# A change to a kernel

A Trainium2 kernel in raw Bass. Each change is traced through the code before it is run; then its result is given, and at the end why.

## The kernel

This version passes the check below. Parts that the changes do not touch are left out, as marked.

~~~python
from contextlib import ExitStack
import numpy as np
import concourse.bass as bass
from concourse import mybir
F32 = mybir.dt.float32
I32 = mybir.dt.int32
BF16 = mybir.dt.bfloat16
U16 = mybir.dt.uint16
ALU = mybir.AluOpType
ACT = mybir.ActivationFunctionType
N = 6250
E = 100000
D = 160
BN = 123
NB = 51
NPAD = BN * NB
LAST = N - (NB - 1) * BN
EC = 782
EPAD = 128 * EC
NOKEY = NPAD - 1
G = 4
GE = 128 * G
NG = 252
ROWS = EPAD + GE
RA, RB = 36, 72
CHA, CHB = 34, 16
NCHA = EC // CHA
SB0, SB1 = 102, 144
SBU = (2, 0, 2, 0)
NT0 = 49
SLOOP = NT0 * sum(SBU)
assert SB0 + 2 * SLOOP + 2 * SB1 == EC and EC % CHA == 0
BLK, LAG = 4, 10
ND2, KT2 = 13, 3
NBK = -(-NB // BLK)
def chunks(c0, n):
    return [(c, min(CHB, c0 + n - c)) for c in range(c0, c0 + n, CHB)]
BCH = [chunks(0, SB0), chunks(SB0 + SLOOP, SB1), chunks(SB0 + 2 * SLOOP + SB1, SB1)]
BL0 = [SB0, SB0 + SLOOP + SB1]
MAGIC = 12582912.0
C_S, C_X = float(np.sin(np.pi / 8)), float(np.cos(np.pi / 8))
R3 = float(np.sqrt(3.0))
LAYERS = [
# ... lines 44 to 48 left out
YC, SRCC, LOCC = 30, 34, 35
SHC, DSTC, LOCB, POSC = 64, 69, 70, 71
_INS = [
# ... lines 52 to 60 left out
def program(nc, A, out):
    ctx = ExitStack()
    with ctx:
        def sb(name, shape, dt=F32):
            return ctx.enter_context(nc.sbuf_tensor(name, shape, dt))
        def sem(name):
            return ctx.enter_context(nc.semaphore(name))
        TA = nc.dram_tensor("TA", (ROWS, RA), F32).ap()
        TB = nc.dram_tensor("TB", (ROWS, RB), F32).ap()
        PB = nc.dram_tensor("PB", (EPAD, RB - 64), F32).ap()
        HT = nc.dram_tensor("HT", (NPAD, D), F32).ap()
        SC = nc.dram_tensor("SC", (NPAD, 192), F32).ap()
        X = sb("X", [BN, NB, D])
        ACC = sb("ACC", [128, NB * 4 * BN])
        WK = sb("WK", [128, 11736])
        NP = WK[:, 8704:11736]
        PS = ctx.enter_context(nc.psum_tensor("PS", [128, 4096], F32))
        ident = sb("ident", [128, 128])
# ... lines 79 to 81 left out
        SA, SCC = sb("SA", [BN, NB]), sb("SCC", [BN, NB])
        STT = sb("STT", [BN, NB, 6])
        MV = sb("MV", [BN, NB, 2])
        VE, RS, NM = sb("VE", [BN, NB]), sb("RS", [BN, NB]), sb("NM", [BN, NB])
        ANG, KK, SN, CS = sb("ANG", [BN, NB]), sb("KK", [BN, NB]), sb("SN", [BN, NB]), sb("CS", [BN, NB])
        TI = [sb("TIA", [64, 256], I32), sb("TIB", [64, 256], I32)]
        BKO = [sb("BKOA", [128, 256]), sb("BKOB", [128, 256])]
        NIF = sb("NIF", [1, 1])
        NI = [sb("NIA", [1, 1], I32), sb("NIB", [1, 1], I32)]
        FLG = sb("FLG", [1, 1], I32)
        WS = [sb("WS0", [64, 128]), sb("WS1", [128, 128]), sb("WS2", [64, 160]), sb("WS3", [64, 128])]
        KV = [sb("KV0", [96, 192]), sb("KV1", [96, 2, 192]), sb("KV2", [96, 192]), sb("KV3", [96, 192])]
        F1 = [sb(f"F1_{l}", [p["kf"], p["hid"]]) for l, p in enumerate(LAYERS)]
        F2 = [sb(f"F2_{l}", [p["hid"], p["wn"]]) for l, p in enumerate(LAYERS)]
        OS = [ACC[0:96, 24000 + o:24000 + o + n] for o, n in ((0, 64), (64, 128), (192, 96), (288, 64))]
        OV = [ACC[0:p, 24352 + o:24352 + o + n] for o, n, p in ((0, 32, 96), (32, 64, 96), (96, 32, 128), (128, 32, 96))]
        OS[1], OV[1] = (t.rearrange("p (a n) -> p a n", a=2) for t in (OS[1], OV[1]))
        WO = [sb(f"WO{l}", [p["ch"], p["nch"], (160, 320, 192, 160)[l]]) for l, p in enumerate(LAYERS)]
        L3W = sb("L3W", [96, 1])
        ZERO = sb("ZERO", [128, 1])
        RSC = sb("RSC", [128, 2])
        def wk(a, n, p=128):
            return WK[0:p, a:a + n]
# ... lines 105 to 110 left out
        PX = ACC[:, 0:EC * (RB - 64)].rearrange("p (c f) -> p c f", f=RB - 64)
# ... lines 112 to 114 left out
        kf, bq, cum, pos = (ACC[:, tb0 + i * EC:tb0 + (i + 1) * EC] for i in range(4))
        bb = ACC[:, tb0 + 4 * EC:tb0 + 4 * EC + 391].bitcast(BF16)
        z16 = ACC[:, tb0 + 4 * EC + 391:tb0 + 4 * EC + 782].bitcast(BF16)
        LT, ONE = NP[:, 0:128], NP[:, 128:256]
        CNT, INC, OFF = (NP[:, 256 + i * NB:256 + (i + 1) * NB] for i in range(3))
        CF = NP[:, 410:411]
        GI, CMP, BASF = NP[:, 640:896], NP[0:NB, 896:1152], NP[:, 1152:1408]
        GRP, DD, DDB, NGF = NP[0:NB, 411:412], NP[0:NB, 412:413], NP[0:NB, 1408:1536], NP[0:1, 413:414]
        ICC = NP[0:NB, 414:415]
        at = 0
        def take(n, p=128):
            nonlocal at
            v = WK[0:p, at:at + n]
            at += n
            return v
        TT = [take(G * RB) for _ in range(4)]
        GB = [take(G * D).rearrange("p (t f) -> p t f", t=G) for _ in range(2)]
        ET = [take(GE) for _ in range(2)]
        HH = [take(GE) for _ in range(2)]
        OH = [take(G * BN).rearrange("p (t f) -> p t f", t=G) for _ in range(2)]
        MS = [take(G * 480) for _ in range(2)]
# ... lines 136 to 138 left out
        tt_ = [take(G * 64).rearrange("p (t f) -> p t f", t=G) for _ in range(1)] * 2
        tp = [take(G * 96).rearrange("p (t c f) -> p t c f", t=G, c=3) for _ in range(1)] * 2
        tw = take(G * 160).rearrange("p (t c f) -> p t c f", t=G, c=5)
        tx = take(G * 96).rearrange("p (t c f) -> p t c f", t=G, c=3)
        assert at <= 11736, at
        SL = [tw.rearrange("p t c f -> p (t c f)")[:, i * 2 * RB:(i + 1) * 2 * RB] for i in range(4)]
        stageM = [WK[:, 5464 + i * CHB * RB:5464 + (i + 1) * CHB * RB] for i in range(2)]
        h = [NP[0:BN, i * 160:(i + 1) * 160] for i in range(4)]
        hT = [NP[:, 640 + i * 384:1024 + i * 384].rearrange("p (a n) -> p a n", a=3) for i in range(2)]
        EV = [NP[0:BN, 1408 + i * 352:1760 + i * 352] for i in range(2)]
        SK = [NP[0:BN, 2112 + i * 192:2304 + i * 192] for i in range(2)]
        OUTB = WK[0:BN, 0:NB * D].rearrange("p (j d) -> p j d", j=NB)
        SB = 10
        SK3 = [WK[0:BN, NB * D + i * SB * D:NB * D + (i + 1) * SB * D].rearrange("p (j d) -> p j d", j=SB) for i in range(2)]
        OO = [WK[0:BN, 2432 + i * 192:2624 + i * 192] for i in range(2)]
        SG = [WK[0:BN, 2816 + i * 96:2912 + i * 96] for i in range(2)]
        FP = [WK[0:BN, 3008 + i * 160:3168 + i * 160] for i in range(2)]
        hz = [WK[0:BN, 3328 + i * 320:3648 + i * 320] for i in range(2)]
        RW = [NP[0:96, 1856 + i * 96:1952 + i * 96] for i in range(4)]
        RWT = [NP[0:96, 2368 + i * 96:2464 + i * 96] for i in range(4)]
        RW3s, RW3v = NP[0:96, 2880:2944], NP[0:96, 2944:2976]
        def bank(i, n=512, p=128):
            return PS[0:p, i * 512:i * 512 + n]
        psW = [PS[:, i * 1024:(i + 1) * 1024].rearrange("p (t f) -> p t f", t=G) for i in range(2)]
        psH, psT = bank(4), bank(5)
        psA = [bank(6), bank(7)]
        psN = [bank(0), bank(1)]
        psO = [bank(i) for i in (2, 3, 0, 1)]
        psC = [bank(4), bank(5)]
# ... lines 168 to 170 left out
        s_d, s_a, s_p = sem("s_d"), sem("s_a"), sem("s_p")
# ... lines 172 to 181 left out
        s_h, s_tp, s_ht, s_po, s_ev, s_xn = (sem(n) for n in ("s_h", "s_tp", "s_ht", "s_po", "s_ev", "s_xn"))
        s_hd = [[sem(f"s_hd{l}{i}") for i in range(2)] for l in range(4)]
        s_oo, s_xo, s_wz, s_wo, s_pa, s_ox, s_tl = (sem(n) for n in ("s_oo", "s_xo", "s_wz", "s_wo", "s_pa", "s_ox", "s_tl"))
# ... lines 185 to 190 left out
        class Edge:
            def __init__(self, l):
                self.L = [sem(f"e{l}_L{i}") for i in range(4)]
                self.G = [sem(f"e{l}_G{i}") for i in range(2)]
                self.T, self.E, self.F1, self.S, self.F2, self.M, self.A, self.V, self.D, self.N = (
                    sem(f"e{l}_{n}") for n in ("T", "E", "F1", "S", "F2", "M", "A", "V", "D", "N"))
        EG = [Edge(l) for l in range(4)]
        block = ctx.enter_context(nc.Block())
        NKEYS = 2
        loads = []
        def kron(l, a, col, W):
            t = KV[l][:, a, :] if l == 1 else KV[l][:, :]
            for c in range(3):
                loads.append((t[32 * c:32 * c + 32, col + 32 * c:col + 32 * c + 32], W))
# ... lines 205 to 227 left out
        places = []
# ... lines 229 to 241 left out
        def ended(lo, t):
            j = t - 1 if lo == 2 else t
            return j // BLK if 0 <= j < NB and (j % BLK == BLK - 1 or j == NB - 1) else None
        def htile(l, j):
            return slice(j * BN, (j + 1) * BN)
        @block.sync
        def _(eng):
# ... lines 249 to 265 left out
            for c in range(0, EC, CHA):
                if k >= 2:
                    eng.wait_ge(s_free, k - 1)
                eng.dma_start(stage[k % 2][:, 0:CHA * RA], v[:, c * RA:(c + CHA) * RA]).then_inc(s_stg[k % 2], 16)
                k += 1
            eng.wait_ge(s_tb, 1)
            eng.dma_start(PB.rearrange("(p c) f -> p (c f)", p=128), ACC[:, 0:EC * (RB - 64)]).then_inc(s_px, 16)
            eng.wait_ge(s_px, 16)
            ev = A["eb"].rearrange("(p c) f -> p c f", p=128)
            pv = PB.rearrange("(p c) f -> p c f", p=128)
            def rows_b(t, c, m, sm):
                st = t[:, 0:m * RB].rearrange("p (c f) -> p c f", f=RB)
                eng.dma_start(st[:, :, 0:64], ev[:, c:c + m, :] if isinstance(c, int) else ev[:, bass.ds(c, m), :])\
                   .then_inc(sm, 16)
                eng.dma_start(st[:, :, 64:RB], pv[:, c:c + m, :] if isinstance(c, int) else pv[:, bass.ds(c, m), :])\
                   .then_inc(sm, 16)
# ... lines 282 to 287 left out
            for d, o in places:
                eng.dma_start(d, o).then_inc(s_wo, 16)
            def put(j):
                eng.wait_ge(s_xo, NB * 3 + j + 1)
                r = BN if j < NB - 1 else LAST
                eng.dma_start(out[j * BN:j * BN + r, :], X[0:r, j, :]).then_inc(s_out, 16)
            for l, p in enumerate(LAYERS):
                e, b = EG[l], 0 if p["t"] == "A" else 1
                R, T = (RA, TA) if b == 0 else (RB, TB)
# ... lines 297 to 303 left out
                n = eng.value_load(NI[b][0:1, 0:1], min_val=NT0 + 1, max_val=NG // 4 - 1)
                def load(i, u):
                    eng.wait_ge(e.M, i * 4 + (u + 1))
                    if l == 2:
                        eng.wait_ge(e.N, i * 4 + (u + 1))
                    r = eng.value_load(TI[b][32:33, bass.ds(i * 4 + (u + 1), 1)], min_val=0, max_val=EPAD)
                    eng.dma_start(TT[u][:, 0:G * R], T[bass.ds(r, GE), :].rearrange("(p t) f -> p (t f)", t=G))\
                       .then_inc(e.L[u], 16)
                if l < 2:
                    def slot(i, u):
                        if not isinstance(i, int) or l:
                            eng.wait_ge(s_bs[u], i * (16 * SBU[u]) + 16 * SBU[u] * NT0 * l)
                            eng.sem_inc(s_sp, 1)
                        rows_b(SL[u], i * sum(SBU) + (BL0[l] + sum(SBU[:u])), SBU[u], s_bl[u])
                    for u in range(4):
                        load(0, u)
                    eng.wait_ge(s_xn, NB * (l + 1))
                    for i in range(2):
                        eng.wait_ge(s_hd[l][i], 16 * (NB - NB // 2 if i == 0 else NB // 2))
                    for u in (0, 2):
                        slot(0, u)
# ... lines 325 to 387 left out
            def fill(st, sl):
                eng.tensor_copy(st[:, :, SRCC:SRCC + 1].bitcast(I32), keyB[:, sl].unsqueeze(2)).then_inc(s_prep, 1)
                eng.tensor_scalar(st[:, :, LOCC:LOCC + 1], keyA[:, sl].unsqueeze(2), 1.0, None, ALU.add).then_inc(s_prep, 1)
            def place(T, ps, st, sm):
                for q in range(st.shape[1]):
                    eng.indirect_dma_start(out=T[:, :], out_offset=bass.IndirectOffsetOnAxis(ap=ps(q), axis=0),
                                           in_=st[:, q, :], in_offset=None).then_inc(sm, 16)
# ... lines 395 to 456 left out
                def gather(i, u):
                    idx = TT[u][:, 0:G * R].rearrange("p (t f) -> p t f", t=G)
                    eng.wait_ge(e.L[u], i * 16 + 16)
                    eng.wait_ge(e.M, i * 4 + (u + 3))
                    eng.sem_inc(s_go, 1)
                    for t in range(G):
                        eng.indirect_dma_start(
                            out=GB[u % 2][:, t, :], out_offset=None, in_=HT[:, :],
                            in_offset=bass.IndirectOffsetOnAxis(ap=idx[:, t, vc:vc + 1].bitcast(I32), axis=0))\
                           .then_inc(e.G[u % 2], 16)
                def scatter(i, u):
                    r = SBU[u]
                    st = SL[u][:, 0:r * RB].rearrange("p (c f) -> p c f", f=RB)
                    eng.wait_ge(s_bl[u], i * 32 + (32 * NT0 * l + 32))
                    eng.sem_inc(s_go, 1)
                    place(TB, lambda q: st[:, q, POSC:POSC + 1].bitcast(I32), st, s_bs[u])
# ... lines 473 to 482 left out
        def _(eng):
# ... lines 484 to 508 left out
            def phase(lo, ln):
# ... lines 510 to 564 left out
                if lo is not None:
                    eng.wait_ge(s_wo, 16 * len(places))
                if lo == 3:
                    for j in range(NB):
# ... lines 569 to 583 left out
            for l, p in enumerate(LAYERS):
# ... lines 585 to 588 left out
                R = RA if b == 0 else RB
                eng.wait_ge(s_xn, base + NB)
                eng.wait_ge(s_ev, base + NB)
                eng.wait_ge(s_bk, NKEYS)
                n = eng.value_load(NI[b][0:1, 0:1], min_val=NT0 + 1, max_val=NG // 4 - 1)
                def edge_t(i, u, d):
                    u2, c = (u + d) % 4, (u + d) // 4
                    ef = TT[u2][:, 0:G * R].rearrange("p (t f) -> p t f", t=G)
                    eng.wait_ge(e.L[u2], i * 16 + (16 * c + 16))
                    if not (isinstance(i, int) and i * 4 + u + d == 0):
                        eng.wait_ge(e.E, i * 4 + (u + d))
                    eng.sem_inc(s_pe, 1)
                    for t in range(G):
                        m = eng.transpose(psT[0:kf_, t * 128:(t + 1) * 128], ef[:, t, p["c0"]:p["c0"] + kf_], ident[:, :])
                    m.then_inc(e.T, 1)
                def edge_f1(i, u, d):
                    q = (u + d) % 2
                    eng.wait_ge(e.E, i * 4 + (u + d + 1))
                    if not (isinstance(i, int) and i * 4 + u + d == 0):
                        eng.wait_ge(e.S, i * 4 + (u + d))
                    eng.sem_inc(s_pe, 1)
                    eng.matmul(psH[0:hid, :], F1[l][:, :], ET[q][0:kf_, :], start=True, stop=True).then_inc(e.F1, 1)
                def edge_f2(i, u, d):
                    q = (u + d) % 2
                    eng.wait_ge(e.S, i * 4 + (u + d + 1))
                    eng.wait_ge(e.M, i * 4 + (u + d + 3))
                    for t in range(G):
                        m = eng.matmul(psW[q][:, t, 0:wn], HH[q][0:hid, t * 128:(t + 1) * 128], F2[l][:, :],
                                       start=True, stop=True)
                    m.then_inc(e.F2, 1)
                def edge_a(i, u):
                    q = u % 2
                    ms = MS[q][:, 0:G * nm].rearrange("p (t f) -> p t f", t=G)
                    eng.wait_ge(e.M, i * 4 + (u + 5))
                    if l == 2:
                        eng.wait_ge(e.N, i * 4 + (u + 5))
                    eng.wait_ge(e.V, i * 4 + (u + 1))
                    for k in range(nch):
                        for t in range(G):
                            m = eng.matmul(psA[q][0:ch, k * BN:(k + 1) * BN], ms[:, t, k * ch:(k + 1) * ch], OH[q][:, t, :],
                                           start=(t == 0), stop=(t == G - 1))
                    m.then_inc(e.A, 1)
                edge_t(0, 0, 0)
                edge_t(0, 0, 1)
                edge_t(0, 0, 2)
                edge_f1(0, 0, 0)
                edge_f1(0, 0, 1)
                edge_f2(0, 0, 0)
                eng.wait_ge(s_az, l + 1)
                eng.matmul(psA[1][0:ch, 0:nch * BN], ACC[0:1, 0:ch], ACC[0:1, 0:nch * BN], start=True, stop=True).then_inc(e.A, 1)
                with eng.Fori(0, n) as i:
                    for u in range(4):
# ... lines 641 to 644 left out
                eng.wait_ge(e.T, n * 4 + 3)
                eng.wait_ge(e.F1, n * 4 + 2)
                eng.wait_ge(e.F2, n * 4 + 1)
                eng.wait_ge(e.E, n * 4 + (2 if l == 2 else 3))
                eng.wait_ge(e.S, n * 4 + 2)
                eng.wait_ge(s_le, l + 1)
                phase(l, l + 1 if l < 3 else None)
        @block.scalar
        def _(eng):
            own = 0
            eng.wait_ge(s_sq, 1)
            eng.activation(bq, bq, ACT.Sqrt, scale=1.0 / 3.0).then_inc(s_sqd, 1)
            def phase(lo, ln):
                def root(k):
                    eng.wait_ge(s_ve, ln * NBK + k + 1)
                    sl = slice(k * BLK, min(NB, (k + 1) * BLK))
                    eng.activation(VE[:, sl], VE[:, sl], ACT.Sqrt).then_inc(s_sd, 1)
# ... lines 662 to 674 left out
                def evac(j):
                    base = ln * NB
                    eng.wait_ge(s_po, base + j + 1)
                    if j >= 2:
                        eng.wait_ge(s_hd[ln][j % 2], (32 if ln >= 2 else 16) * (j // 2))
                    if base + j >= 2:
                        eng.wait_ge(s_xn, base + j - 1)
                    w = 352 if ln == 2 else 320
                    eng.activation(EV[j % 2][:, 0:w], nR[j % 2][0:BN, 0:w], ACT.Copy,
                                   scale=Z1[:, j:j + 1] if ln in (0, 3) else 1.0).then_inc(s_ev, 1)
                def store(j):
                    eng.wait_ge(s_ev, ln * NB + j + 1)
                    eng.dma_start(HT[htile(ln, j), :], EV[j % 2][:, 0:160]).then_inc(s_hd[ln][j % 2], 16)
                    if ln >= 2:
                        k = 192 if ln == 2 else 160
                        eng.dma_start(SC[htile(ln, j), 0:k], EV[j % 2][:, 160:160 + k]).then_inc(s_hd[ln][j % 2], 16)
                def gate(j):
                    eng.wait_ge(s_o, j + 1)
                    if j >= 2:
                        eng.wait_ge(s_xo, 2 * NB + j - 1)
                    eng.activation(SG[j % 2], OO[j % 2][:, 0:96], ACT.Sigmoid).then_inc(s_sg, 1)
                def clear(j):
                    if j == 0:
                        eng.wait_ge(s_wz, 5)
                        if lo == 1:
                            a = NB * LAYERS[1]["nch"] * BN
                            eng.activation(ACC[:, a:], ZERO[:, :].to_broadcast([128, NB * BN]), ACT.Copy)
                    eng.wait_ge(s_oo, lo * NB + j + 1)
                    m = LAYERS[lo]["nch"] * BN
                    x = eng.activation(ACC[:, j * m:(j + 1) * m], ZERO[:, :].to_broadcast([128, m]), ACT.Copy)
                    if j == NB - 1:
                        x.then_inc(s_az, 1)
                def spare(j):
                    eng.wait_ge(s_oo, lo * NB + j + 1)
                    eng.activation(OUTB[:, j, :], psO[j % 4][0:BN, 0:160], ACT.Copy).then_inc(s_ox, 1)
# ... lines 710 to 736 left out
            for l, p in enumerate(LAYERS):
# ... lines 738 to 742 left out
                def edge_e(i, u, d):
                    eng.wait_ge(e.T, i * 4 + (u + d + 1))
                    if not (isinstance(i, int) and i * 4 + u + d < 2):
                        eng.wait_ge(e.F1, i * 4 + (u + d - 1))
                    eng.activation(ET[(u + d) % 2][0:kf_, :], psT[0:kf_, :], ACT.Copy).then_inc(e.E, 1)
                def edge_s(i, u, d):
                    eng.wait_ge(e.F1, i * 4 + (u + d + 1))
                    if not (isinstance(i, int) and i * 4 + u + d < 2):
                        eng.wait_ge(e.F2, i * 4 + (u + d - 1))
                    eng.activation(HH[(u + d) % 2][0:hid, :], psH[0:hid, :], p["fn"], scale=p["scale"]).then_inc(e.S, 1)
                if l == 2:
                    eng.sem_inc(e.N, 4)
                edge_e(0, 0, 0)
                edge_e(0, 0, 1)
                if l != 2:
                    edge_e(0, 0, 2)
                edge_s(0, 0, 0)
                edge_s(0, 0, 1)
                def edge_n(i, u):
                    q = u % 2
                    tb = TT[u][:, 0:G * RB].rearrange("p (t f) -> p t f", t=G)
                    m4 = MS[q][:, 0:G * 480].rearrange("p (t f) -> p t f", t=G)
                    eng.wait_ge(e.D, i * (4 * ND2) + (u * ND2 + KT2))
                    for t in range(G):
                        for c in range(3):
                            m = eng.activation(m4[:, t, 96 + 128 * c:160 + 128 * c], tt_[q][:, t, :], ACT.Copy,
                                               scale=tb[:, t, SHC + c:SHC + c + 1])
                    m.then_inc(e.N, 1)
                with eng.Fori(0, n) as i:
                    for u in range(4):
                        if l == 2:
                            edge_n(i, u)
                            edge_e(i, u, 2)
                            edge_s(i, u, 2)
                        else:
                            edge_s(i, u, 2)
                            edge_e(i, u, 3)
                eng.wait_ge(s_le, l + 1)
                phase(l, l + 1 if l < 3 else None)
        @block.vector
        def _(eng):
            own = 0
            def v(ins):
                nonlocal own
                own += 1
                ins.then_inc(s_d, 1)
                return own
            def w_(k=None):
                eng.wait_ge(s_d, own if k is None else k)
            eng.wait_ge(s_key, 32)
            eng.wait_ge(s_nx, 16)
            v(eng.memset(z16, 0.0))
            def rank(ps, b, sm):
                k = 0
                v_ = 0
                for q in range(NB):
                    t = (cum, kf)[q % 2]
                    eng.tensor_tensor_scan(t, masks[:, q, :], z16, OFF[:, q:q + 1], ALU.add, ALU.add).then_inc(sm, 1)
                    v_ += 1
                    eng.wait_ge(sm, v_)
                    eng.copy_predicated(pos, masks[:, q, :].bitcast(U16), t).then_inc(sm, 1)
                    v_ += 1
                eng.wait_ge(sm, v_)
                eng.tensor_copy(ps, pos).then_inc(s_pos, 1)
# ... lines 807 to 888 left out
            eng.sem_inc(s_tb, 1)
            eng.wait_ge(s_w, 16 * len(loads))
            eng.wait_ge(s_g, 12)
            r32 = float(1 / np.sqrt(32.0))
            r96 = float(1 / np.sqrt(96.0))
            def mul(t, c):
                v(eng.tensor_scalar(t, t, float(c), None, ALU.mult))
# ... lines 896 to 918 left out
            eng.wait_ge(s_x, 64)
            v(eng.tensor_tensor(SA[:, :], Z1, Z3[:, :], ALU.mult))
            v(eng.tensor_tensor(SCC[:, :], Z2, Z3[:, :], ALU.mult))
            w_()
            eng.sem_inc(s_ws, 1)
            def phase(lo, ln):
                if ln is not None:
# ... lines 926 to 928 left out
                def stats(k):
                    js = range(k * BLK, min(NB, (k + 1) * BLK))
                    sl = slice(js[0], js[-1] + 1)
                    if lo is not None:
                        eng.wait_ge(s_xo, lo * NB + js[-1] + 1)
                    for j in js:
                        v(eng.bn_stats(STT[:, j, :], X[:, j, :]))
                    w_()
                    for j in js:
                        v(eng.bn_aggr(MV[:, j, :], STT[:, j, :]))
                    w_()
                    eng.tensor_scalar(VE[:, sl], MV[:, sl, 1], 1e-5, None, ALU.add).then_inc(s_ve, 1)
                def norm(k):
                    sl = slice(k * BLK, min(NB, (k + 1) * BLK))
                    eng.wait_ge(s_sd, ln * NBK + k + 1)
                    v(eng.reciprocal(RS[:, sl], VE[:, sl]))
                    w_()
                    eng.scalar_tensor_tensor(out=NM[:, sl], in0=MV[:, sl, 0], scalar=-1.0, in1=RS[:, sl],
                                             op0=ALU.mult, op1=ALU.mult).then_inc(s_st, 1)
                def hscale(j):
                    eng.wait_ge(s_h, NB + j + 1)
                    if j >= 2:
                        eng.wait_ge(s_tp, NB + j - 1)
                    for c0, m in ((0, 64), (64, 96)):
                        o = hz[j % 2][:, 2 * c0:2 * c0 + 2 * m].rearrange("p (a f) -> p a f", a=2)
                        x = eng.tensor_tensor(o, h[j % 4][:, c0:c0 + m].unsqueeze(1).to_broadcast([BN, 2, m]),
                                              ZZ[:, :, j:j + 1].to_broadcast([BN, 2, m]), ALU.mult)
                    x.then_inc(s_hz, 1)
                def hcopy(j):
                    base = ln * NB
                    eng.wait_ge(s_tp, base + j + 1)
                    if base + j >= 2:
                        eng.wait_ge(s_po, base + j - 1)
                    t, o = hT[j % 2], nT[j % 2].rearrange("p (a n) -> p a n", a=4)
                    r, a = (128, 3) if ln == 1 else (64, 2)
                    eng.tensor_copy(t[0:r, 0, 0:BN], o[0:r, 0, 0:BN])
                    eng.tensor_copy(t[0:96, 1:a, 0:BN], o[0:96, 1:a, 0:BN]).then_inc(s_ht, 1)
                def xnode(j):
                    eng.wait_ge(s_ev, ln * NB + j + 1)
                    if ln < 2:
                        eng.tensor_tensor(X[:, j, :], X[:, j, :], EV[j % 2][:, 160:320], ALU.add).then_inc(s_xn, 1)
                    else:
                        eng.sem_inc(s_xn, 1)
# ... lines 972 to 996 left out
                def fin2(j):
                    eng.wait_ge(s_sg, j + 1)
                    o, s, f = OO[j % 2], SG[j % 2], FP[j % 2]
                    v(eng.tensor_tensor(f[:, 0:64], o[:, 0:64], s[:, 0:64], ALU.mult))
                    v(eng.tensor_tensor(f[:, 64:160].rearrange("p (c w) -> p c w", c=3),
                                        o[:, 96:192].rearrange("p (c w) -> p c w", c=3),
                                        s[:, 64:96].unsqueeze(1).to_broadcast([BN, 3, 32]), ALU.mult))
                    w_()
                    eng.tensor_tensor(X[:, j, :], X[:, j, :], f, ALU.add).then_inc(s_xo, 1)
# ... lines 1006 to 1057 left out
            for l, p in enumerate(LAYERS):
# ... lines 1059 to 1062 left out
                R = RA if b == 0 else RB
# ... lines 1064 to 1066 left out
                n = eng.value_load(NI[b][0:1, 0:1], min_val=NT0 + 1, max_val=NG // 4 - 1)
                ch, na = p["ch"], p["nch"] * BN
                acc = ACC[0:ch, 0:NB * na].rearrange("p (j f) -> p j f", j=NB)
                ND = 10 if l != 2 else ND2
                def bucket(i, u):
                    return eng.value_load(TI[b][0:1, bass.ds(i * 4 + u, 1)], min_val=0, max_val=NB - 1)
                def add(i, u, q, j):
                    eng.wait_ge(e.A, i * 4 + (u + 2))
                    eng.tensor_tensor(acc[:, bass.ds(j, 1), :], acc[:, bass.ds(j, 1), :],
                                      psA[q][0:ch, 0:na].unsqueeze(1), ALU.add).then_inc(e.V, 1)
                with eng.Fori(0, n) as i:
                    for u in range(4):
# ... lines 1079 to 1084 left out
                        W = psW[q]
                        done = 0
                        def op(ins):
                            nonlocal done
                            ins.then_inc(e.D, 1)
                            done += 1
                            return done
                        def need(k):
                            eng.wait_ge(e.D, i * (4 * ND) + (u * ND + k))
                        y1 = tb[:, :, yc + 1:yc + 4] if l != 2 else tb[:, :, yc:yc + 3]
                        y1b = y1.unsqueeze(3)
# ... lines 1096 to 1101 left out
                        eng.wait_ge(e.G[q], i * 128 + (u // 2 * 64 + 64))
                        if l != 2:
                            y0 = tb[:, :, yc:yc + 1]
                            need(1)
                            kp = op(eng.tensor_tensor(tp[q], e1, y1b.to_broadcast([128, G, 3, 32]), ALU.mult))
                            ky = op(eng.tensor_tensor(ty[q], e0, y0.to_broadcast([128, G, 64]), ALU.mult))
                            eng.wait_ge(e.F2, i * 4 + (u + 1))
                            kt = op(eng.tensor_tensor(tt_[q], W[:, :, 64:128], e0, ALU.mult))
                            ku = op(eng.tensor_tensor(tu[q], W[:, :, 128:160], y0.to_broadcast([128, G, 32]), ALU.mult))
                            j = bucket(i, u)
                            need(kp)
                            kq = op(eng.tensor_tensor(tq[q], tp[q][:, :, 0, :], tp[q][:, :, 1, :], ALU.add))
                            need(ky)
                            op(eng.tensor_tensor(m4[:, :, 0:64], W[:, :, 0:64], ty[q], ALU.mult))
                            need(kq)
                            kr = op(eng.tensor_tensor(tq[q], tq[q], tp[q][:, :, 2, :], ALU.add))
                            need(kt)
                            op(eng.tensor_tensor(mv[:, :, :, 0:64], tt_[q].unsqueeze(2).to_broadcast([128, G, 3, 64]),
                                                 y1b.to_broadcast([128, G, 3, 64]), ALU.mult))
                            need(kr)
                            op(eng.tensor_tensor(m4[:, :, 64:96], W[:, :, 160:192], tq[q], ALU.mult))
                            need(ku)
                            op(eng.engine_nop()) if False else None
                            eng.tensor_tensor(mv[:, :, :, 64:96], tu[q].unsqueeze(2).to_broadcast([128, G, 3, 32]),
                                              e1, ALU.mult).then_inc(e.M, 1)
                        else:
                            need(1)
                            kp = op(eng.tensor_tensor(tp[q], e1, y1b.to_broadcast([128, G, 3, 32]), ALU.mult))
                            eng.wait_ge(e.F2, i * 4 + (u + 1))
                            eng.wait_ge(e.N, i * 4 + (u + 4))
                            kt = op(eng.tensor_tensor(tt_[q], W[:, :, 64:128], e0, ALU.mult))
                            assert kt == KT2
                            kw = op(eng.tensor_tensor(tw[:, :, 0:3, :], e1,
                                                      W[:, :, 192:224].unsqueeze(2).to_broadcast([128, G, 3, 32]), ALU.mult))
                            op(eng.tensor_tensor(m4[:, :, 0:64], W[:, :, 0:64], e0, ALU.mult))
# ... lines 1137 to 1162 left out
                eng.wait_ge(e.V, n * 4 + 1)
                eng.wait_ge(e.F1, n * 4 + 2)
                eng.wait_ge(e.F2, n * 4 + 1)
                eng.wait_ge(e.T, n * 4 + 3)
                if l < 2:
# ... lines 1168 to 1173 left out
def kernel(**inputs):
# ... lines 1175 to 1179 left out
    def rows(t, n):
        return _np.concatenate([t, _np.zeros((n - t.shape[0],) + t.shape[1:], t.dtype)])
    def key(t):
        return _np.concatenate([t, _np.full((EPAD - E,), NOKEY, t.dtype)])
# ... lines 1184 to 1197 left out
    for name in _INS:
        t = host[name]
        arrays[f"in_{name}"] = t
        args[name] = nc.dram_tensor(f"in_{name}", t.shape, _mybir.dt.from_np(t.dtype), kind="ExternalInput").ap()
    o = nc.dram_tensor("out_0", (N, D), _mybir.dt.float32, kind="ExternalOutput").ap()
# ... lines 1203 to 1208 left out
~~~

## The check

Each version is built for the chip and then run in the instruction-level simulator with its race detector on. The run must end, and the outputs must be finite and agree with the reference within bounds. A version can fail by a data race, a semaphore race, a deadlock, NaN or inf, wrong values, a read of memory that it has not written, or a refusal by the build. The simulator fills memory that was never written with NaN and refuses most reads of bytes that still belong to an earlier tile.

## Change 1, to the kernel above

~~~diff
--- before.py
+++ after.py
@@ -31,7 +31,7 @@
 SLOOP = NT0 * sum(SBU)
 assert SB0 + 2 * SLOOP + 2 * SB1 == EC and EC % CHA == 0
 BLK, LAG = 4, 10
-ND2, KT2 = 13, 3
+ND, KT = 13, 3
 NBK = -(-NB // BLK)
 def chunks(c0, n):
     return [(c, min(CHB, c0 + n - c)) for c in range(c0, c0 + n, CHB)]
@@ -92,6 +92,14 @@
         WS = [sb("WS0", [64, 128]), sb("WS1", [128, 128]), sb("WS2", [64, 160]), sb("WS3", [64, 128])]
         KV = [sb("KV0", [96, 192]), sb("KV1", [96, 2, 192]), sb("KV2", [96, 192]), sb("KV3", [96, 192])]
         F1 = [sb(f"F1_{l}", [p["kf"], p["hid"]]) for l, p in enumerate(LAYERS)]
+        FB = [sb(f"FB{l}", [6 * p["kf"], p["hid"]], BF16) if l != 2 else None for l, p in enumerate(LAYERS)]
+        at3 = {0: (24512, 24662), 1: (24762, 24912), 3: (23860, 25012)}
+        FP3, FR = {}, {}
+        for l, (a3, ar) in at3.items():
+            nf, hid = LAYERS[l]["kf"], LAYERS[l]["hid"]
+            FP3[l] = [ACC[0:nf, a3 + i * hid // 2:a3 + (i + 1) * hid // 2].bitcast(BF16) for i in range(3)]
+            FR[l] = ACC[0:nf, ar:ar + hid]
+        identb = sb("identb", [128, 128], BF16)
         F2 = [sb(f"F2_{l}", [p["hid"], p["wn"]]) for l, p in enumerate(LAYERS)]
         OS = [ACC[0:96, 24000 + o:24000 + o + n] for o, n in ((0, 64), (64, 128), (192, 96), (288, 64))]
         OV = [ACC[0:p, 24352 + o:24352 + o + n] for o, n, p in ((0, 32, 96), (32, 64, 96), (96, 32, 128), (128, 32, 96))]
@@ -141,7 +149,10 @@
         tw = take(G * 160).rearrange("p (t c f) -> p t c f", t=G, c=5)
         tx = take(G * 96).rearrange("p (t c f) -> p t c f", t=G, c=3)
         assert at <= 11736, at
-        SL = [tw.rearrange("p t c f -> p (t c f)")[:, i * 2 * RB:(i + 1) * 2 * RB] for i in range(4)]
+        twf = tw.rearrange("p t c f -> p (t c f)")
+        XS = [twf[:, i * 144:(i + 1) * 144].bitcast(BF16).rearrange("p (t f) -> p t f", t=G) for i in range(4)]
+        XR = twf[:, 576:624].rearrange("p (t f) -> p t f", t=G)
+        SL = [tx.rearrange("p t c f -> p (t c f)")[:, u * RB:(u + 2) * RB] for u in range(4)]
         stageM = [WK[:, 5464 + i * CHB * RB:5464 + (i + 1) * CHB * RB] for i in range(2)]
         h = [NP[0:BN, i * 160:(i + 1) * 160] for i in range(4)]
         hT = [NP[:, 640 + i * 384:1024 + i * 384].rearrange("p (a n) -> p a n", a=3) for i in range(2)]
@@ -161,6 +172,7 @@
             return PS[0:p, i * 512:i * 512 + n]
         psW = [PS[:, i * 1024:(i + 1) * 1024].rearrange("p (t f) -> p t f", t=G) for i in range(2)]
         psH, psT = bank(4), bank(5)
+        psTb = bank(5).bitcast(BF16)
         psA = [bank(6), bank(7)]
         psN = [bank(0), bank(1)]
         psO = [bank(i) for i in (2, 3, 0, 1)]
@@ -192,8 +204,8 @@
             def __init__(self, l):
                 self.L = [sem(f"e{l}_L{i}") for i in range(4)]
                 self.G = [sem(f"e{l}_G{i}") for i in range(2)]
-                self.T, self.E, self.F1, self.S, self.F2, self.M, self.A, self.V, self.D, self.N = (
-                    sem(f"e{l}_{n}") for n in ("T", "E", "F1", "S", "F2", "M", "A", "V", "D", "N"))
+                self.T, self.E, self.F1, self.S, self.F2, self.M, self.A, self.V, self.D, self.N, self.X = (
+                    sem(f"e{l}_{n}") for n in ("T", "E", "F1", "S", "F2", "M", "A", "V", "D", "N", "X"))
         EG = [Edge(l) for l in range(4)]
         block = ctx.enter_context(nc.Block())
         NKEYS = 2
@@ -242,6 +254,10 @@
         def ended(lo, t):
             j = t - 1 if lo == 2 else t
             return j // BLK if 0 <= j < NB and (j % BLK == BLK - 1 or j == NB - 1) else None
+        for l in (0, 1, 3):
+            nf = LAYERS[l]["kf"]
+            for i, k in enumerate((0, 1, 2, 0, 1, 0)):
+                places.append((FB[l][nf * i:nf * (i + 1), :], FP3[l][k]))
         def htile(l, j):
             return slice(j * BN, (j + 1) * BN)
         @block.sync
@@ -304,8 +320,7 @@
                 n = eng.value_load(NI[b][0:1, 0:1], min_val=NT0 + 1, max_val=NG // 4 - 1)
                 def load(i, u):
                     eng.wait_ge(e.M, i * 4 + (u + 1))
-                    if l == 2:
-                        eng.wait_ge(e.N, i * 4 + (u + 1))
+                    eng.wait_ge(e.N, i * 4 + (u + 1))
                     r = eng.value_load(TI[b][32:33, bass.ds(i * 4 + (u + 1), 1)], min_val=0, max_val=EPAD)
                     eng.dma_start(TT[u][:, 0:G * R], T[bass.ds(r, GE), :].rearrange("(p t) f -> p (t f)", t=G))\
                        .then_inc(e.L[u], 16)
@@ -597,8 +612,16 @@
                     eng.wait_ge(e.L[u2], i * 16 + (16 * c + 16))
                     if not (isinstance(i, int) and i * 4 + u + d == 0):
                         eng.wait_ge(e.E, i * 4 + (u + d))
+                    if l != 2:
+                        if d == 3:
+                            eng.wait_ge(e.D, i * (4 * ND) + (u + 1) * ND)
+                        else:
+                            eng.wait_ge(e.X, 1)
                     eng.sem_inc(s_pe, 1)
                     for t in range(G):
+                        if l != 2:
+                            m = eng.transpose(psTb[0:6 * kf_, t * 128:(t + 1) * 128], XS[u2][:, t, 0:6 * kf_], identb[:, :])
+                            continue
                         m = eng.transpose(psT[0:kf_, t * 128:(t + 1) * 128], ef[:, t, p["c0"]:p["c0"] + kf_], ident[:, :])
                     m.then_inc(e.T, 1)
                 def edge_f1(i, u, d):
@@ -607,7 +630,11 @@
                     if not (isinstance(i, int) and i * 4 + u + d == 0):
                         eng.wait_ge(e.S, i * 4 + (u + d))
                     eng.sem_inc(s_pe, 1)
-                    eng.matmul(psH[0:hid, :], F1[l][:, :], ET[q][0:kf_, :], start=True, stop=True).then_inc(e.F1, 1)
+                    if l != 2:
+                        m = eng.matmul(psH[0:hid, :], FB[l][:, :], ET[q].bitcast(BF16)[0:6 * kf_, 0:GE], start=True, stop=True)
+                    else:
+                        m = eng.matmul(psH[0:hid, :], F1[l][:, :], ET[q][0:kf_, :], start=True, stop=True)
+                    m.then_inc(e.F1, 1)
                 def edge_f2(i, u, d):
                     q = (u + d) % 2
                     eng.wait_ge(e.S, i * 4 + (u + d + 1))
@@ -620,14 +647,14 @@
                     q = u % 2
                     ms = MS[q][:, 0:G * nm].rearrange("p (t f) -> p t f", t=G)
                     eng.wait_ge(e.M, i * 4 + (u + 5))
-                    if l == 2:
-                        eng.wait_ge(e.N, i * 4 + (u + 5))
+                    eng.wait_ge(e.N, i * 4 + (u + 5))
                     eng.wait_ge(e.V, i * 4 + (u + 1))
                     for k in range(nch):
                         for t in range(G):
                             m = eng.matmul(psA[q][0:ch, k * BN:(k + 1) * BN], ms[:, t, k * ch:(k + 1) * ch], OH[q][:, t, :],
                                            start=(t == 0), stop=(t == G - 1))
                     m.then_inc(e.A, 1)
+                eng.wait_ge(s_wo, 16 * len(places))
                 edge_t(0, 0, 0)
                 edge_t(0, 0, 1)
                 edge_t(0, 0, 2)
@@ -645,7 +672,7 @@
                 eng.wait_ge(e.T, n * 4 + 3)
                 eng.wait_ge(e.F1, n * 4 + 2)
                 eng.wait_ge(e.F2, n * 4 + 1)
-                eng.wait_ge(e.E, n * 4 + (2 if l == 2 else 3))
+                eng.wait_ge(e.E, n * 4 + 2)
                 eng.wait_ge(e.S, n * 4 + 2)
                 eng.wait_ge(s_le, l + 1)
                 phase(l, l + 1 if l < 3 else None)
@@ -655,6 +682,8 @@
             eng.wait_ge(s_sq, 1)
             eng.activation(bq, bq, ACT.Sqrt, scale=1.0 / 3.0).then_inc(s_sqd, 1)
             def phase(lo, ln):
+                if ln is not None:
+                    eng.sem_inc(EG[ln].N, 4)
                 def root(k):
                     eng.wait_ge(s_ve, ln * NBK + k + 1)
                     sl = slice(k * BLK, min(NB, (k + 1) * BLK))
@@ -744,39 +773,36 @@
                     eng.wait_ge(e.T, i * 4 + (u + d + 1))
                     if not (isinstance(i, int) and i * 4 + u + d < 2):
                         eng.wait_ge(e.F1, i * 4 + (u + d - 1))
-                    eng.activation(ET[(u + d) % 2][0:kf_, :], psT[0:kf_, :], ACT.Copy).then_inc(e.E, 1)
+                    if l != 2:
+                        m = eng.activation(ET[(u + d) % 2].bitcast(BF16)[0:6 * kf_, 0:GE], psTb[0:6 * kf_, 0:GE], ACT.Copy)
+                    else:
+                        m = eng.activation(ET[(u + d) % 2][0:kf_, :], psT[0:kf_, :], ACT.Copy)
+                    m.then_inc(e.E, 1)
                 def edge_s(i, u, d):
                     eng.wait_ge(e.F1, i * 4 + (u + d + 1))
                     if not (isinstance(i, int) and i * 4 + u + d < 2):
                         eng.wait_ge(e.F2, i * 4 + (u + d - 1))
                     eng.activation(HH[(u + d) % 2][0:hid, :], psH[0:hid, :], p["fn"], scale=p["scale"]).then_inc(e.S, 1)
-                if l == 2:
-                    eng.sem_inc(e.N, 4)
                 edge_e(0, 0, 0)
                 edge_e(0, 0, 1)
-                if l != 2:
-                    edge_e(0, 0, 2)
                 edge_s(0, 0, 0)
                 edge_s(0, 0, 1)
                 def edge_n(i, u):
                     q = u % 2
-                    tb = TT[u][:, 0:G * RB].rearrange("p (t f) -> p t f", t=G)
-                    m4 = MS[q][:, 0:G * 480].rearrange("p (t f) -> p t f", t=G)
-                    eng.wait_ge(e.D, i * (4 * ND2) + (u * ND2 + KT2))
+                    R, y1 = (RB, SHC) if l == 2 else (RA, YC + 1)
+                    tb = TT[u][:, 0:G * R].rearrange("p (t f) -> p t f", t=G)
+                    m4 = MS[q][:, 0:G * (96 + 3 * vb)].rearrange("p (t f) -> p t f", t=G)
+                    eng.wait_ge(e.D, i * (4 * ND) + (u * ND + KT))
                     for t in range(G):
                         for c in range(3):
-                            m = eng.activation(m4[:, t, 96 + 128 * c:160 + 128 * c], tt_[q][:, t, :], ACT.Copy,
-                                               scale=tb[:, t, SHC + c:SHC + c + 1])
+                            m = eng.activation(m4[:, t, 96 + vb * c:160 + vb * c], tt_[q][:, t, :], ACT.Copy,
+                                               scale=tb[:, t, y1 + c:y1 + c + 1])
                     m.then_inc(e.N, 1)
                 with eng.Fori(0, n) as i:
                     for u in range(4):
-                        if l == 2:
-                            edge_n(i, u)
-                            edge_e(i, u, 2)
-                            edge_s(i, u, 2)
-                        else:
-                            edge_s(i, u, 2)
-                            edge_e(i, u, 3)
+                        edge_n(i, u)
+                        edge_e(i, u, 2)
+                        edge_s(i, u, 2)
                 eng.wait_ge(s_le, l + 1)
                 phase(l, l + 1 if l < 3 else None)
         @block.vector
@@ -919,6 +945,18 @@
             eng.wait_ge(s_x, 64)
             v(eng.tensor_tensor(SA[:, :], Z1, Z3[:, :], ALU.mult))
             v(eng.tensor_tensor(SCC[:, :], Z2, Z3[:, :], ALU.mult))
+            v(eng.tensor_copy(identb[:, :], ident[:, :]))
+            for l in (0, 1, 3):
+                v(eng.tensor_copy(FP3[l][0], F1[l][:, :]))
+            w_()
+            for l in (0, 1, 3):
+                v(eng.tensor_tensor(FR[l], F1[l][:, :], FP3[l][0], ALU.subtract))
+            w_()
+            for l in (0, 1, 3):
+                v(eng.tensor_copy(FP3[l][1], FR[l]))
+            w_()
+            for l in (0, 1, 3):
+                v(eng.tensor_tensor(FP3[l][2], FR[l], FP3[l][1], ALU.subtract))
             w_()
             eng.sem_inc(s_ws, 1)
             def phase(lo, ln):
@@ -1067,7 +1105,27 @@
                 n = eng.value_load(NI[b][0:1, 0:1], min_val=NT0 + 1, max_val=NG // 4 - 1)
                 ch, na = p["ch"], p["nch"] * BN
                 acc = ACC[0:ch, 0:NB * na].rearrange("p (j f) -> p j f", j=NB)
-                ND = 10 if l != 2 else ND2
+                def parts(u):
+                    c0, kf = p["c0"], p["kf"]
+                    ef = TT[u][:, 0:G * RA].rearrange("p (t f) -> p t f", t=G)[:, :, c0:c0 + kf]
+                    x, xr = XS[u], XR[:, :, 0:kf]
+                    hh = x[:, :, 0:3 * kf].rearrange("p t (a f) -> p t a f", a=3)
+                    mm = x[:, :, 3 * kf:5 * kf].rearrange("p t (a f) -> p t a f", a=2)
+                    return (lambda: eng.tensor_copy(hh, ef.unsqueeze(2).to_broadcast([128, G, 3, kf])),
+                            lambda: eng.tensor_tensor(xr, ef, x[:, :, 0:kf], ALU.subtract),
+                            (lambda: eng.tensor_copy(mm, xr.unsqueeze(2).to_broadcast([128, G, 2, kf])),
+                             lambda: eng.tensor_tensor(x[:, :, 5 * kf:6 * kf], xr, x[:, :, 3 * kf:4 * kf], ALU.subtract)))
+                if l != 2:
+                    m = 32 if l >= 2 else 16
+                    eng.wait_ge(s_hd[l][0], m * (NB - NB // 2))
+                    eng.wait_ge(s_hd[l][1], m * (NB // 2))
+                    for u in range(3):
+                        eng.wait_ge(e.L[u], 16)
+                        x0, x1, x2 = parts(u)
+                        for x in (x0, x1) + x2:
+                            v(x())
+                            w_()
+                    eng.sem_inc(e.X, 1)
                 def bucket(i, u):
                     return eng.value_load(TI[b][0:1, bass.ds(i * 4 + u, 1)], min_val=0, max_val=NB - 1)
                 def add(i, u, q, j):
@@ -1102,11 +1160,15 @@
                         eng.wait_ge(e.G[q], i * 128 + (u // 2 * 64 + 64))
                         if l != 2:
                             y0 = tb[:, :, yc:yc + 1]
+                            u3 = (u + 3) % 4
+                            x0, x1, x2 = parts(u3)
                             need(1)
                             kp = op(eng.tensor_tensor(tp[q], e1, y1b.to_broadcast([128, G, 3, 32]), ALU.mult))
+                            eng.wait_ge(e.F2, i * 4 + (u + 1))
+                            eng.wait_ge(e.N, i * 4 + (u + 4))
+                            kt = op(eng.tensor_tensor(tt_[q], W[:, :, 64:128], e0, ALU.mult))
+                            assert kt == KT
                             ky = op(eng.tensor_tensor(ty[q], e0, y0.to_broadcast([128, G, 64]), ALU.mult))
-                            eng.wait_ge(e.F2, i * 4 + (u + 1))
-                            kt = op(eng.tensor_tensor(tt_[q], W[:, :, 64:128], e0, ALU.mult))
                             ku = op(eng.tensor_tensor(tu[q], W[:, :, 128:160], y0.to_broadcast([128, G, 32]), ALU.mult))
                             j = bucket(i, u)
                             need(kp)
@@ -1115,22 +1177,26 @@
                             op(eng.tensor_tensor(m4[:, :, 0:64], W[:, :, 0:64], ty[q], ALU.mult))
                             need(kq)
                             kr = op(eng.tensor_tensor(tq[q], tq[q], tp[q][:, :, 2, :], ALU.add))
-                            need(kt)
-                            op(eng.tensor_tensor(mv[:, :, :, 0:64], tt_[q].unsqueeze(2).to_broadcast([128, G, 3, 64]),
-                                                 y1b.to_broadcast([128, G, 3, 64]), ALU.mult))
+                            eng.wait_ge(e.L[u3], i * 16 + (16 * ((u + 3) // 4) + 16))
+                            eng.wait_ge(e.T, i * 4 + (u + 1))
+                            k0 = op(x0())
                             need(kr)
                             op(eng.tensor_tensor(m4[:, :, 64:96], W[:, :, 160:192], tq[q], ALU.mult))
-                            need(ku)
-                            op(eng.engine_nop()) if False else None
+                            need(k0)
+                            k1 = op(x1())
                             eng.tensor_tensor(mv[:, :, :, 64:96], tu[q].unsqueeze(2).to_broadcast([128, G, 3, 32]),
                                               e1, ALU.mult).then_inc(e.M, 1)
+                            need(k1)
+                            k2 = op(x2[0]())
+                            need(k2)
+                            op(x2[1]())
                         else:
                             need(1)
                             kp = op(eng.tensor_tensor(tp[q], e1, y1b.to_broadcast([128, G, 3, 32]), ALU.mult))
                             eng.wait_ge(e.F2, i * 4 + (u + 1))
                             eng.wait_ge(e.N, i * 4 + (u + 4))
                             kt = op(eng.tensor_tensor(tt_[q], W[:, :, 64:128], e0, ALU.mult))
-                            assert kt == KT2
+                            assert kt == KT
                             kw = op(eng.tensor_tensor(tw[:, :, 0:3, :], e1,
                                                       W[:, :, 192:224].unsqueeze(2).to_broadcast([128, G, 3, 32]), ALU.mult))
                             op(eng.tensor_tensor(m4[:, :, 0:64], W[:, :, 0:64], e0, ALU.mult))
~~~

### Trace

1. Hunks in order.
 - ND/KT are now global: 13 and 3.
 - New SBUF tensors FB[l] (6·kf rows, bf16) and identb; FP3 and FR are views of ACC at 23860 and up.
 - tw is recarved into XS[0..3] (144 words each) and XR (48 words). SL moves to tx.
 - psTb is a bf16 view of bank 5. Semaphore e.X is new.
 - places gains 18 DMAs into FB.
 - load waits on e.N in every layer.
 - PE: edge_t transposes XS with waits on e.D or e.X, edge_f1 uses FB, edge_a waits on e.N, a wait on s_wo is added, and the final e.E wait is n*4+2.
 - Scalar: the e.N seed moves into phase, and edge_e, edge_n and the loop order change.
 - Vector: FP3 preparation, parts(), a prologue, and a new body for l != 2.

2. Layout of WK. Takes: TT 1152, GB to 2432, ET to 3456, HH to 4480, OH to 5464, MS to 9304. The tail is tt_ 256, tp 384, tw 640, tx 384, ending at most at 11736. If the end is 11736, tw is 10712:11352 and tx 11352:11736. XS uses 4·144=576 words, and XR takes 576:624, inside 640. Per t, XS has 72 bf16 and XR 12 words, so kf may be up to 12. LAYERS is left out; kf is not guessed further.

3. SL: u=0 gives tx 0:144, u=2 gives 144:288. SL[1] and SL[3] overlap these, but `SBU = (2, 0, 2, 0)` gives them no rows, and `for u in (0, 2)` fills only the other two. The printed tx has no use in the l != 2 body. Slots do not meet XS, which lies in tw.

4. ACC views. ACC has 51·4·123=25092 words. FP3[0] is 24512:24662, FR 24662:24762, which fits hid up to 100; layer 1 follows to 25012. Layer 3's FR starts at 25012, leaving 80 words; with hid 80 its FP3 ends at 23980, below OS at 24000. Do the sort buffers still live there? The bf16 masks would need 51·391=19941 words, and five more EC columns end at 23851, below 23860, if tb0 is 19941 (that line is left out). Does layer 0's accumulator reach FP3? `a = NB * LAYERS[1]["nch"] * BN` plus NB*BN must fill ACC, so nch of layer 1 is 3 and its accumulator ends at 18819. Layer 0's nch is not printed. The clearing of the rest comes at lo == 1, behind s_oo, while PE has already passed `eng.wait_ge(s_wo, 16 * len(places))` before layer 0.

5. Split of F1. FP3[0]=bf16(F1), FR=F1-FP3[0], FP3[1]=bf16(FR), FP3[2]=FR-FP3[1]; each stage is separated by w_(). Any mul of F1 lies in left-out lines, and a w_() there is unseen. `s_ws` follows the last w_(). FB stacks parts 0,1,2,0,1,0. XS stacks h,h,h,m,m,l: hh covers 0:3kf, mm 3kf:5kf, the last 5kf:6kf. The product keeps h·(F0+F1+F2), m·(F0+F1), l·F0, so the lost terms are about 2^-24 relative. All 6·kf columns are written before a transpose reads them.

6. Operand rules. Transposes have bf16 input, bf16 output and bf16 identity. The Trainium skill's PSUM page says that 1- or 2-byte transposes write aligned words in pairs, with correct placement for unit steps of even length starting on a 4-byte boundary: 128 columns at t·128 meet this. 512 bf16 columns take 1 KiB of bank 5. ScalarE reads bf16 from PSUM legally and writes SBUF. The matmul has bf16 on both sides, K=6·kf at most 72, N=512 fp32 in one bank.

7. D counts for l != 2. Old: hidden 1, kp, ky, kt, ku, kq, m4, kr, mv, m4 = 10, matching the old constant. New: hidden 1, kp 2, kt 3, ky 4, ku 5, kq 6, m4 7, kr 8, k0 9, m4 10, k1 11, k2 12, last 13. `assert kt == KT` holds, and 13 equals ND.

8. Removed waits. need(kt) goes with its reader, now ScalarE: `eng.wait_ge(e.D, ... + KT)`. need(ku) protected tu for the final mv; need(k0)=9 is above ku=5. XR: k1 is awaited before both readers, and the next group's need(1) covers the previous group's last reads. tt_ is a single buffer: before kt of group g comes e.N ≥ g+4, which is the seed 4 plus edge_n of group g-1.

9. XS lifetime. Group g writes XS[(g+3)%4]; group g-1's transposes read it last. `eng.wait_ge(e.T, i * 4 + (u + 1))` covers groups 0..g. For g=0, u3=3, L[3] ≥ 16. For i=1,u=2, u3=1, the wait is 16+16+16=48: the third load, group 9=6+3, correct. PE reads group g+3 after D ≥ (g+1)·13, all four parts. The prologue handles groups 0..2 and e.X follows w_().

10. Could this circle? The four left-out PE lines presumably hold t(g+3), f1(g+2), f2(g+1), a(g). t(g+3) needs vector group g and E ≥ g+3. Vector group g needs F2(g), N of g-1, L(g+3) and T ≥ g+1; each comes from PE or sync work of trip g-1 or earlier. Load of g+3 wants M and N of g-1. edge_e(g,2) needs T(g+2) and F1 ≥ g+1. edge_s(g,2) needs f1(g+2), whose S ≥ g+2 is met. Prologue: t(2) needs E ≥ 2, which edge_e 0 and 1 give. The M seed must come before the vector prologue; it is unseen.

11. Last trip: T ends at 4n+3, F1 at 4n+2, E at 2+4n, matching the changed wait n*4+2. L waits in vector equal the ones PE already had for t(g+3), so no missing load arises.

12. The e.N seed is now at phase start. Could load of the next layer overwrite TT while edge_n reads it? Scalar passes `s_le` first. Vector's A ≥ 4n+2 implies the last A, which waited for the last N. The same chain keeps MS safe. MS[q] against A(g-2): edge_n waits D of group g, and the vector's earlier add waited for that A, if the left-out call keeps the order of layer 2.

13. Aliases of XS with phase buffers: EV is WK 10112:10816, SK 10816:11200, and SK3[1], of the last phase, 9760:11360. Vector waits s_hd[l][0] and [1] at 16·26 and 16·25 (doubled for l ≥ 2) before writing XS, so the EV stores have read. SK readers are in earlier phases. After the loop T ≥ 4n+3 and the later adds precede s_le, so evac and SK loads come after XS use. tx against RWT and RW3: setup reads end before s_xn.

14. vb in edge_n: the name must exist in lines 738 to 742 or in the enclosing scope, and these are left out. Columns match with vb=96 for l != 2 (mv 64:96 within 96) and 128 for l=2. The SBUF total cannot be formed; growth is 256 bytes for identb plus about 560 for FB.

15. Weighing: no printed line shows a fault. The riskiest access is the vector's overwrite of XS four groups deep while PE transposes it; the e.T wait and PE's e.D wait close it. Residual risk sits in vb, the space total and unseen waits. The forecast is a pass.

Verdict before the run: it passes the check (chance of passing: 76 in 100).

### Result

The version failed with a data race.

~~~text
RaceCondition: Single-core race (core 0)
WRITE(WK) without proper synchronization with prior op READ(WK) which is DVE instruction #588, but this WRITE is only synchronized with DVE instructions through #587.
Prior Instruction I-13878 : DVE TensorTensor wait:S[s_ev]>=50 out=[dt.float32@X_set+7840:[[8160, 123], [1, 160]]] in=[dt.float32@X_set+7840:[[8160, 123], [1, 160]], dt.float32@WK_set+10624:[[11736, 123], [1, 160]]] op=AluOpType.add  update:S[s_xn]++1
Current Instruction I-13895 : DVE TensorCopy wait:S[e0_L0]>=16 out=[dt.bfloat16@WK_set+21424:[[23472, 128], [72, 4], [1, 36]]] in=[dt.float32@WK_set:[[11736, 128], [36, 4], [0, 3], [1, 12]]]  update:S[s_d]++1
~~~

## Trying a fix

The prior instruction waits for s_ev at 50 and adds at X offset 7840 = 49·160: it is xnode(49) of phase 0. It reads EV[1][:, 160:320], which starts at WK 8704+1408+352+160 = 10624 and ends at 10784. The current instruction waits for e0_L0 at 16: it is the new prologue's x0() for u = 0. Its bf16 offset 21424 is WK word 10712, the start of XS[0]. The two overlap from 10712. Step 13 of the trace checked EV's stores through s_hd and omitted this Vector reader; store and xnode are independent, and program order alone does not cover the overwrite. The reader itself increments s_xn, so the prologue has to wait for NB * (l + 1) there. That count covers every node of the phase, also for layer 1; layer 3 only counts sem_inc.

~~~diff
--- before.py
+++ after.py
@@ -1118,4 +1118,5 @@
                 if l != 2:
                     m = 32 if l >= 2 else 16
+                    eng.wait_ge(s_xn, NB * (l + 1))
                     eng.wait_ge(s_hd[l][0], m * (NB - NB // 2))
                     eng.wait_ge(s_hd[l][1], m * (NB // 2))
~~~

All s_xn increments up to NB * (l + 1) come from Vector code before the prologue, so the wait cannot close a circle, and no later increment can come before it. Together with the `s_hd` waits it finishes both EV readers before any XS write. No space or D count changes. The remaining risk is a second fault in code not yet reached, such as the scalar edge_n writes, the moved SL slots or vb; a pass is more likely than not. Chance of passing: 73 in 100.

The patched version passed the check.

The run confirms that the added wait cures the reported race, and nothing else in the change failed the check; the patched version was not run on a chip. No part of the change is given up. Vector now also waits for `xnode(50)`, whose read of WK 10272:10432 does not meet XS, so count 50 would do in layer 0. In layer 3 the count stands for `sem_inc` alone. The try calls store and `xnode` independent. That is too strong: `evac` waits for `s_xn`, which links the stores to the earlier adds, but not to the last ones.

## Why change 1 failed

The message supplies the rule: queue order on VectorE does not count as synchronization, so a VectorE write over words that an earlier VectorE instruction reads needs a wait or an explicit drain that reaches that reader's own completion. Before the change, Sync's slots wrote these words, behind its own `eng.wait_ge(s_xn, NB * (l + 1))`; Vector's printed body for `l != 2` did not write them.

On a chip, harm is unlikely: the Trainium skill's PSUM page calls the queue strict FIFO, and its VectorE page draws the last input consumed before the next op. Its measured stale cases are read-after-write, and `xnode(50)` likely lies between. It gives no measured write-after-read case; not run.

The trace in hindsight. Step 13 went wrong by leaving out `xnode`, the reader on Vector itself. Its sentence on the stores holds: "Vector waits s_hd[l][0] and [1] ... before writing XS, so the EV stores have read." In layers 0 and 1 those stores read EV columns 0:160, words 10464:10624 of EV[1], which do not meet XS at all. No Vector wait printed between `xnode` and the prologue's writes covers the last adds: `evac(50)` waits for s_xn at 49, so the s_hd chain proves adds 0 to 48 only.

The same gap holds by code for layer 1 (`ln < 2`), though no message shows it; the patched version closes it with the same line.

Step 15's "no printed line shows a fault" falls with step 13: the reader, EV's words and the write to XS are all printed. Step 10 says that N of g-1 comes from PE or sync work; it comes from `edge_n` on ScalarE, and this slip has no part in the failure.

Step 14's "about 560" bytes for FB rests on values of hid that are not printed. The D counts of step 7, the L value 48 in step 9 and the words of step 2 recount correctly.

To carry over. When a new write reuses scratch of an earlier phase, list every reader of the overlapping words, the same engine's included. For each, check that a wait, direct or through a chain of waits, or an explicit drain reaches its own completion for the last trips, not just the count of the DMA that reads a neighbouring slice.
